# A change to a kernel

A Trainium2 kernel in raw Bass. Each change is traced through the code before it is run; then its result is given, and at the end why.

## The inputs

The reference program's inputs, by name, type and shape:

~~~text
L0_attn_hidden_states: float32 [1, 1024, 512]
L0_attn_qkv_w: float32 [12288, 512]
L0_attn_out_w: float32 [512, 4096]
L0_attn_gate_w: float32 [4096, 512]
L0_attn_norm_w: float32 [4096]
L0_ffn_w1: float32 [1376, 512]
L0_ffn_w3: float32 [1376, 512]
L0_ffn_w2: float32 [512, 1376]
L0_ffn_lora_A1: float32 [16, 512]
L0_ffn_lora_B1: float32 [1376, 16]
L0_ffn_lora_A3: float32 [16, 512]
L0_ffn_lora_B3: float32 [1376, 16]
L0_ffn_lora_A2: float32 [16, 1376]
L0_ffn_lora_B2: float32 [512, 16]
L1_attn_w_qkv: float32 [1536, 512]
L1_attn_q_ln_w: float32 [512]
L1_attn_q_ln_b: float32 [512]
L1_attn_k_ln_w: float32 [512]
L1_attn_k_ln_b: float32 [512]
L1_attn_w_out: float32 [512, 512]
L1_ffn_inter_w: float32 [512, 2048]
L1_ffn_inter_b: float32 [2048]
L1_ffn_output_w: float32 [2048, 512]
L1_ffn_output_b: float32 [512]
~~~

## The kernel

This version passes the check below. Parts that the changes do not touch are left out, as marked.

~~~python
import concourse.bass as bass
from concourse import mybir
from contextlib import ExitStack
F32 = mybir.dt.float32
F32R = mybir.dt.float32r
BF16 = mybir.dt.bfloat16
ALU = mybir.AluOpType
ACT = mybir.ActivationFunctionType
AX = mybir.AxisListType
P = 128
T = 1024
NT = T // P
D = 512
KT = D // P
# ... lines 15 to 18 left out
NG = H0 // G4
# ... lines 20 to 26 left out
WC = 512 + P
# ... lines 28 to 35 left out
F0_EARLY, F0_LATE = range(4), range(4, NT)
A1_EARLY, A1_LATE = range(5), range(5, NT)
F1_EARLY, F1_LATE = range(4), range(4, NT)
XH = 2 * KT * T
EARLY = 3 * KT * D
def split_hi(engine, hi, src):
    return engine.tensor_scalar(hi, src, 1.0, 0.0, ALU.mult, ALU.add)
# ... lines 43 to 45 left out
class Sems:
# ... lines 47 to 54 left out
    def handles(self):
        return list(self._known.values())
def clear(nc, *used):
    numbers = sorted(h.num for sems in used for h in sems.handles())
# ... lines 59 to 63 left out
def release(nc, *used):
    for sems in used:
        for handle in sems.handles():
# ... lines 67 to 71 left out
def ln_vector(nc, dve, s, b, tiles, x_ready=None, after=None):
    ahead = 3
    def stats(i):
        t = tiles[i]
        if x_ready is not None:
            x_ready(t)
        nc.vector.bn_stats(b["stats"][:, t, :], b["x"][:, t, :]).then_inc(s("ln_stats"), 1)
        dve.wait_ge(s("ln_stats"), i + 1)
        nc.vector.bn_aggr(b["meanvar"][:, t, :], b["stats"][:, t, :]).then_inc(s("ln_meanvar"), 1)
    for i in range(min(ahead, len(tiles))):
        stats(i)
    for i, t in enumerate(tiles):
        if i + ahead < len(tiles):
            stats(i + ahead)
        dve.wait_ge(s("ln_hi"), i + 1)
        nc.vector.tensor_tensor(b["xh_l"][:, :, t * P:(t + 1) * P], b["bank"](t).rearrange("p (k q) -> p k q", k=KT),
                                b["xh_h"][:, :, t * P:(t + 1) * P], ALU.subtract).then_inc(s("ln_lo"), 1)
        if after is not None:
            after(t)
# ... lines 91 to 101 left out
def ln_scalar(nc, act, s, b, tiles, after=None):
# ... lines 103 to 117 left out
def ln_tensor(nc, pe, s, b, tiles, some):
    for t in some:
        pe.wait_ge(s("ln_normed"), tiles.index(t) + 1)
# ... lines 121 to 125 left out
    nc.tensor.matmul(out, w_hi, x_hi, start=start, stop=False)
    nc.tensor.matmul(out, w_hi, x_lo, start=False, stop=False)
    return nc.tensor.matmul(out, w_lo, x_hi, start=False, stop=stop)
def f0_split_a(nc, pool, s, top):
    pool.wait_ge(s("la_in"), 16)
    split_hi(nc.gpsimd, top["f0_la_h"][:, :], top["f0_la"][:, :]).then_inc(s("la_hi"), 1)
    pool.wait_ge(s("la_hi"), 1)
    nc.gpsimd.tensor_tensor(top["f0_la_l"][:, :], top["f0_la"][:, :], top["f0_la_h"][:, :], ALU.subtract
                            ).then_inc(s("la_split"), 1)
def f0_split_w(nc, pool, s, top, w, n):
    raw, w_h, w_l = top[f"f0_raw{w}"], top[f"f0_w{w}_h"], top[f"f0_w{w}_l"]
    split_hi(nc.gpsimd, w_h[:, :], raw[:, :]).then_inc(s(f"w{w}_hi"), 1)
# ... lines 138 to 141 left out
    nc.gpsimd.tensor_tensor(w_l[:, :], raw[:, 0:512], w_h[:, 0:512], ALU.subtract).then_inc(s(f"w{w}_split"), 1)
def stage_attention0(nc, top, a):
    x_dram, wpair, wg0, wv, wout, cst_dram, normw_dram = (
        a[n] for n in ("x_in", "a0_wpair", "a0_wg0", "a0_wv", "a0_wout", "a0_cst", "a0_normw"))
    ctx = ExitStack()
    with ctx:
        def sb(name, shape, dt=F32):
            return ctx.enter_context(nc.sbuf_tensor(f"a0_{name}", shape, dt))
        s0 = Sems(nc, "a0_begin", BEGIN)
        s = Sems(nc, "a0")
        s2 = Sems(nc, "a0_next")
        ps = ctx.enter_context(nc.psum_tensor("a0_ps", [P, 8, BANK], F32))
        flat = ps[:, :, :].rearrange("p b c -> p (b c)")
# ... lines 155 to 160 left out
        w_h, w_l = sb("w_h", [P, WP], F32R), sb("w_l", [P, WP], F32R)
        wv_h, wv_l = sb("wv_h", [P, KT, D], F32R), sb("wv_l", [P, KT, D], F32R)
        raw = sb("raw", [P, WP])
# ... lines 164 to 185 left out
        LNB = [ps[:, 4 + i % 4, :] for i in range(NT)]
        b = dict(top, bank=lambda t: LNB[TO.index(t)], xn=th[1][:, :].rearrange("p (a b) -> p a b", a=2))
# ... lines 188 to 194 stand in the diff
        TIMES = {"p1": [(xh_h[:, k, X1], xh_l[:, k, X1]) for k in (0, 1)],
                 "p2": [(xh_h[:, k, X1], xh_l[:, k, X1]) for k in (2, 3)],
# ... lines 197 to 207 left out
        def _(sp):
            def load_pair(g, i):
                h, at = divmod(i, 6)
                sp.wait_ge(s("wx_ready"), 6 * g + i)
                sp.dma_start(raw[:, 0:A11 + 256], wpair[g + h, at, :, 0:512]).then_inc(s("raw_x_in"), 16)
                sp.wait_ge(s("wy_ready"), 6 * g + i)
                sp.dma_start(raw[:, A12:A22 + 256], wpair[g + h, at, :, 512:1024]).then_inc(s("raw_y_in"), 16)
# ... lines 215 to 229 left out
            sp.dma_start(raw[:, 0:A11 + 256], wpair[0, 0, :, 0:512]).then_inc(s("raw_x_in"), 16)
            sp.dma_start(raw[:, A12:A22 + 256], wpair[0, 0, :, 512:1024]).then_inc(s("raw_y_in"), 16)
# ... lines 232 to 290 left out
            sp.wait_ge(s("p4"), 6 * NG - 1)
            sp.dma_start(top["f0_la"][:, :], a["f0_lora_a"]).then_inc(s2("la_in"), 16)
            for w in (1, 3):
                sp.dma_start(top[f"f0_raw{w}"][:, :], a[f"f0_w{w}"][0]).then_inc(s2(f"raw{w}_in"), 16)
# ... lines 295 to 297 left out
        def _(pool):
            nc.gpsimd.memset(top["neg_half"][:, :], -0.5).then_inc(s("pool_const"), 1)
            pool.wait_ge(s("pool_const"), 1)
            def both(to_h, to_l, src, done, hi, n):
                split_hi(nc.gpsimd, to_h, src).then_inc(hi, 1)
                pool.wait_ge(hi, n + 1)
                nc.gpsimd.tensor_tensor(to_l, src, to_h, ALU.subtract).then_inc(done, 1)
            def add_weights(g, i):
# ... lines 306 to 314 left out
                nc.gpsimd.tensor_tensor(raw[:, S2:S2 + 256], raw[:, S1:S1 + 256], raw[:, A11:A11 + 256], ALU.subtract
                                        ).then_inc(s("s2"), 1)
                pool.wait_ge(s("s2"), p + 1)
# ... lines 318 to 497 left out
        def _(dve):
# ... lines 499 to 513 left out
            def differences(t):
# ... lines 515 to 532 left out
                nc.vector.tensor_tensor(t4, one[:, 256:512], t2, ALU.subtract).then_inc(s0("t_made"), 1)
# ... lines 534 to 597 left out
            def add_out(pair, i, units=(UNIT[0], UNIT[1], UNIT[0], UNIT[1])):
                if i == 0 and not (isinstance(pair, int) and pair == 0):
                    dve.wait_ge(s("out_added"), 4 * pair)
                dve.wait_ge(s("out_done"), 4 * pair + i + 1)
                a = acc[:, 2 * i:2 * i + 2, :].rearrange("p a b -> p (a b)")
                nc.vector.tensor_tensor(a, a, units[i], ALU.add).then_inc(s("out_added"), 1)
# ... lines 604 to 669 left out
            def x_out(t):
                if t % 2 == 0:
                    add_out(2 * NG - 1, t // 2, (UNIT[0], UNIT[1], TU, UNIT[0]))
                    dve.wait_ge(s("out_added"), 8 * NG - 3 + t // 2)
                if t == 0:
                    dve.wait_ge(s("rms_ready"), 1)
                    dve.wait_ge(s("x_again_in"), 16)
# ... lines 677 to 683 stand in the diff
                out, at = ps[:, BANKS[name], :], FACTOR[name]
                for k in range(2):
                    w = slice(at + k * P, at + (k + 1) * P)
                    last = mm3(nc, out, w_h[:, w], w_l[:, w], *TIMES[name][k], k == 0, k == 1)
# ... lines 688 to 723 left out
            def output_pair(pair, free):
                pe.wait_ge(s("g_ready"), 2 * pair + 2)
                pe.wait_ge(s("o_ready"), 2 * pair + 2)
                for i in range(4):
                    for wait in (free[0:1], free[1:], [(s("out_added"), 4 * pair + 1)],
# ... lines 729 to 813 left out
            for k in range(KT):
                pe.wait_ge(*((s0("first_v"), 1), (s0("second_v"), 1), (s("wv_ready"), 1), (s("wv_ready"), 2))[k])
                for i in range(2):
                    if k == 0:
                        pe.wait_ge(s0("ln_lo"), i + 1)
# ... lines 819 to 822 left out
            for i in range(2, NT):
# ... lines 824 to 826 left out
                pe.wait_ge(s0("ln_lo"), i + 1)
# ... lines 828 to 847 left out
            for t in range(4):
                if t % 2 == 0:
                    pe.wait_ge(*after_out(8 * NG - 4)[t // 2])
# ... lines 851 to 862 left out
            for t in range(NT):
                if t >= 6:
                    pe.wait_ge(s("out_added"), 8 * NG - 3)
# ... lines 866 to 869 left out
            ln_tensor(nc, pe, s2, b2, F0_EARLY, F0_EARLY)
        release(nc, s0)
    return s, s2
def stage_ffn0(nc, top, a, past):
    w1_dram, w3_dram, w2_dram, lora_b2_dram = (a[n] for n in ("f0_w1", "f0_w3", "f0_w2", "f0_lora_b2"))
    ctx = ExitStack()
    with ctx:
# ... lines 877 to 882 stand in the diff
        LOW = [ps[0:LR, 3, :], ps[0:LR, 5, :]]
# ... lines 884 to 887 left out
        raw = {1: top["f0_raw1"], 3: top["f0_raw3"], 2: sb("raw2", [P, WC])}
        w_h = {w: top[f"f0_w{w}_h"] for w in (1, 3)}
        w_l = {w: top[f"f0_w{w}_l"] for w in (1, 3)}
        a2_st, b2, b2_st = top["f0_a2"], top["f0_b2"], top["f0_b2_st"]
        la_h, la_l = top["f0_la_h"], top["f0_la_l"]
        w2m = sb("w2m", [P, NF0, D])
        w2_h, w2_l = sb("w2_h", [P, 2, D], F32R), sb("w2_l", [P, 2, D], F32R)
        low_st = sb("low_st", [LR, T], F32R)
        silu = sb("silu", [P, 2, BANK])
        g = sb("g", [P, BANK])
        g_h, g_l = sb("g_h", [P, NF0, T], F32R), sb("g_l", [P, NF0, T], F32R)
        x = top["x"]
# ... lines 900 to 909 stand in the diff
                if f >= 2:
                    sp.wait_ge(s("w1_split"), f - 1)
                sp.dma_start(raw[1][:, :], w1_dram[f]).then_inc(s("raw1_in"), 16)
                if f >= 2:
                    sp.wait_ge(s("w3_split"), f - 1)
                sp.dma_start(raw[3][:, :], w3_dram[f]).then_inc(s("raw3_in"), 16)
                sp.wait_ge(s("w2_merged"), f)
                sp.dma_start(raw[2][:, :], w2_dram[f]).then_inc(s("raw2_in"), 16)
            sp.wait_ge(s("h3_done"), 2 * NF0)
            sp.wait_ge(s("delta_done"), NF0)
            sp.dma_start(top["a1_raw"][:, :], a["a1_wqkv"][0]).then_inc(s2("raw_in"), 16)
        @block.gpsimd
        def _(pool):
            def split(w, f):
                pool.wait_ge(s(f"raw{w}_in"), 16 * f)
                pool.wait_ge(s(f"h{w}_done"), 2 * f)
                f0_split_w(nc, pool, s, top, w, f - 1)
            def split_a2(f):
# ... lines 928 to 932 left out
                split_hi(nc.gpsimd, a2_st[:, :], raw[2][:, 512:WC]).then_inc(s("a2_hi"), 1)
                pool.wait_ge(s("a2_hi"), f + 1)
                nc.gpsimd.tensor_tensor(a2_st[LO_S, :], raw[2][LO_S, 512:WC], a2_st[LO_S, :],
                                        ALU.subtract).then_inc(s("a2_split"), 1)
                pool.wait_ge(s("a2_split"), f + 1)
            def split_w2(f):
# ... lines 939 to 941 left out
                split_hi(nc.gpsimd, w2_h[:, f % 2, :], w2m[:, f, :]).then_inc(s("w2_hi"), 1)
# ... lines 943 to 945 left out
            def split_next(k):
                w = slice(k * D, (k + 1) * D)
                if k == 0:
                    pool.wait_ge(s2("raw_in"), 16)
                split_hi(nc.gpsimd, top["a1_w_h"][:, w], top["a1_raw"][:, w]).then_inc(s2("w_hi"), 1)
                pool.wait_ge(s2("w_hi"), k + 1)
                nc.gpsimd.tensor_tensor(top["a1_w_l"][:, w], top["a1_raw"][:, w], top["a1_w_h"][:, w], ALU.subtract
                                        ).then_inc(s2("w_split"), 1)
# ... lines 954 to 956 left out
            split_hi(nc.gpsimd, b2_st[:, :], b2[:, :]).then_inc(s("b2_hi"), 1)
            pool.wait_ge(s("b2_hi"), 1)
            nc.gpsimd.tensor_tensor(b2_st[LO, :], b2[LO, :], b2_st[LO, :], ALU.subtract).then_inc(s("b2_split"), 1)
# ... lines 960 to 974 left out
            pool.wait_ge(s2("w_split"), KT)
# ... lines 976 to 992 left out
        def _(dve):
# ... lines 994 to 1003 left out
            def product(f, half):
# ... lines 1005 to 1014 left out
                nc.vector.tensor_tensor(g_l[:, f, to], g[:, :], g_h[:, f, to], ALU.subtract).then_inc(s("g_split"), 1)
# ... lines 1016 to 1019 left out
            def add_out(t):
                dve.wait_ge(s("out_done"), t + 1)
                nc.vector.tensor_tensor(x[:, t, :], x[:, t, :], OUT[t], ALU.add).then_inc(s("out_added"), 1)
                dve.wait_ge(s("out_added"), t + 1)
            ln_vector(nc, dve, s2, b2nd, A1_EARLY, add_out, lambda t: add_out(t + 3) if t >= 2 else None)
        @block.tensor
        def _(pe):
            def lowered(half):
                if half:
                    pe.wait_ge(s("ln_lo"), 4)
# ... lines 1030 to 1049 left out
            def close_hidden(w, f, half):
# ... lines 1051 to 1053 left out
                nc.tensor.matmul(HID[w][half], w_h[w][0:LR, 512:WC], low_st[:, q], start=False, stop=True
                                 ).then_inc(s(f"h{w}_done"), 1)
            def delta(f):
                pe.wait_ge(s("a2_split"), f + 1)
                pe.wait_ge(s("b2_split"), 1)
                if f:
# ... lines 1060 to 1066 stand in the diff
                if k % 2:
                    ln_tensor(nc, pe, s, b, F0_LATE, (F0_LATE[2 + k // 2],))
# ... lines 1069 to 1099 left out
            for i in range(NT):
                out(NF0 - 2, i)
                out(NF0 - 1, i).then_inc(s("out_done"), 1)
                if i >= 4:
                    ln_tensor(nc, pe, s2, b2nd, A1_EARLY, (i - 4,))
# ... lines 1105 to 1115 stand in the diff
QK = 2 * NT
TURNS = [(m, 8 * c + 4 * half, b) for c, half, m in ((0, 0, 7), (0, 1, 10), (1, 0, 14), (1, 1, 18)) for b in range(KT)]
TURNS = [(m + b // 2, first, b) for m, first, b in TURNS]
AFTER = 3 * NT - 2
PROJ_BANK = [m % PROJ if m < AFTER else m - AFTER for m in range(3 * NT)]
# ... lines 1121 to 1124 left out
QUADS = H1 // 4
PAIRS = H1 // 2
# ... lines 1127 to 1136 left out
def units(m):
    return [u for u, (at, _, _) in enumerate(TURNS) if at == m]
# ... lines 1139 to 1170 left out
MAX_AT = counted()
def paced(g):
    if g == QUADS - 1:
        return [0] * 3 + [1] * 9 + [2] * 12
    items = list(MAX_AT)
    first = MAX_AT[(2 * g + 2, AHEAD)]
    last = MAX_AT[(2 * g + 4, AHEAD)] if g < QUADS - 2 else MAX_AT[("row", 2 * g + 3)] + 1
# ... lines 1178 to 1180 left out
    for _, _, n in STEPS:
        for _ in range(2):
# ... lines 1183 to 1189 stand in the diff
    pr = [on(f"pr{i}", [P, 4, BANK]) for i in (2, 0, 1)]
    on_raw = [on(n, [P, T], F32R) for n in ("K0", "Q0")]
    over_w = ExitStack()
    with over_w:
# ... lines 1194 to 1204 stand in the diff
        M = [ps[:, 4 + i, :] for i in range(3)]
        O = ps[:, 7, :]
# ... lines 1207 to 1213 stand in the diff
        later = sb("later", [P, P])
        identb, laterb = sb("identb", [P, P], BF16), sb("laterb", [P, P], BF16)
# ... lines 1216 to 1223 left out
        with early:
            def over(name, shape, dt=F32):
                return early.enter_context(nc.sbuf_tensor(f"a1_{name}", shape, dt))
            cl = over("cl", [P, R, D])
            full = over("full", [P, 2, BANK])
            xn = over("xn", [P, 2, D])
        on_cl = [sb(n, [P, T], F32R) for n in ("K1", "Q1", "K2", "Q2")]
# ... lines 1231 to 1233 left out
        xh_h, xh_l, raw = top["xh_h"], top["xh_l"], top["a1_raw"]
        raw_slopes = [full[:, :, :].rearrange("p r c -> p (r c)"), cl[:, R - 2:R, :].rearrange("p r c -> p (r c)")]
# ... lines 1236 to 1242 stand in the diff
            return turned["qk"[c] + part][:, feature, t * P:t * P + BANK]
        def score_at(g, n, i):
            return 2 * NS * g + 2 * n + i
        def stack(queue, p, kind, heads=range(2)):
            tiles, parts = ((KTs, ("k_h", "k_l", "k_h")), (QT, ("q_h", "q_h", "q_l")))[kind]
            to, landed = tiles[p % SETS].bitcast(F32), s(f"stack_in{p % SETS}")
            if p < SETS:
                if kind:
                    queue.wait_ge(s("set_clear" if p < 3 else "late_clear"), p % 3 + 1)
                elif p == 0:
                    queue.wait_ge(qs("w_split"), 2 * KT)
                elif p < 3:
                    queue.wait_ge(qs("turned"), 12 if p == 1 else 16)
# ... lines 1256 to 1258 left out
            for h in heads:
                e, r = 2 * p + h, ROWS * h
                block, first = divmod(e * DH1, P)
# ... lines 1262 to 1265 left out
                if kind == 0:
                    queue.dma_start(to[r:r + 2, :], slopes[0].bitcast(F32)[2 * e:2 * e + 2, :]).then_inc(landed, 16)
                    if p < SETS:
                        queue.dma_start(to[r + 2:r + AUG, :], slopes[0].bitcast(F32)[KBASE:KBASE + AUG - 2, :]
                                        ).then_inc(landed, 16)
                else:
                    if p < SETS:
                        queue.dma_start(to[r:r + 2, :], slopes[1].bitcast(F32)[QBASE:QBASE + 2, :]).then_inc(landed, 16)
                    queue.dma_start(to[r + 2:r + 5, :], slopes[1].bitcast(F32)[3 * e:3 * e + 3, :]).then_inc(landed, 16)
        def stacked(p):
# ... lines 1276 to 1281 stand in the diff
                sp.dma_start(raw[:, :], a["a1_wqkv"][c]).then_inc(qs("raw_in"), 16)
                if c == 1:
# ... lines 1284 to 1294 left out
            def max_row(p):
                sp.wait_ge(s("max_taken"), MAX_AT[("row", p)] + 1)
                for h in range(2):
                    row = ROWS * h + MAXROW
                    sp.dma_start(QT[p % SETS][row:row + 1, :].bitcast(F32).rearrange("o (t q) -> o t q", t=NT),
                                 crow[p % 2][NT * h:NT * h + NT, :].bitcast(F32)).then_inc(s(f"max_in{p % SETS}"), 16)
# ... lines 1301 to 1311 left out
            for g in range(QUADS - 1):
                if g:
                    stack_both(2 * g + 4)
                max_row(2 * g + 2)
# ... lines 1316 to 1321 stand in the diff
                pool.wait_ge(qs("raw_in"), 16 * c)
                for k in tiles:
                    w = slice(k * D, (k + 1) * D)
                    split_hi(nc.gpsimd, w_h[c % 2][:, w], raw[:, w]).then_inc(qs("w_hi"), 1)
                    pool.wait_ge(qs("w_hi"), KT * (c - 1) + k + 1)
                    nc.gpsimd.tensor_tensor(w_l[c % 2][:, w], raw[:, w], w_h[c % 2][:, w], ALU.subtract
                                            ).then_inc(qs("w_split"), 1)
            def moments(m):
                r = slice(m % R, m % R + 1)
                pool.wait_ge(qs("stats"), m + 1)
                nc.gpsimd.tensor_scalar(ve[:, r], mv[:, m % R, 1:2], 1.0, EPS, ALU.mult, ALU.add).then_inc(qs("ve"), 1)
                pool.wait_ge(qs("ve"), m + 1)
                nc.gpsimd.tensor_tensor(rs[:, r], ve[:, r], top["neg_half"][:, 0:1], ALU.pow).then_inc(qs("rs"), 1)
                pool.wait_ge(qs("rs"), m + 1)
                nc.gpsimd.tensor_scalar(sh[:, r], mv[:, m % R, 0:1], rs[:, r], -1.0, ALU.mult, ALU.mult
                                        ).then_inc(qs("sh"), 1)
# ... lines 1338 to 1348 left out
            split(1)
            pool.wait_ge(qs("slopes_in"), 32)
# ... lines 1351 to 1373 stand in the diff
            def high(u):
                _, first, feature = TURNS[u]
                c = first // NT
                act.wait_ge(qs("turned"), u + 1)
                if u == 0:
                    act.wait_ge(qs("wb_in"), 16)
                nc.scalar.activation(target(u, "_h"), ps[:, PROJ + u % 2, :], ACT.Identity,
# ... lines 1381 to 1391 left out
            def take_output(g, half):
                act.wait_ge(s("values_done"), NS * g + (4, NS)[half])
                if g:
# ... lines 1395 to 1401 stand in the diff
                    act.wait_ge(qs("sh"), m + 1)
# ... lines 1403 to 1422 left out
        def _(dve):
# ... lines 1424 to 1427 left out
            def whole(u):
                _, first, feature = TURNS[u]
                c = first // NT
                dve.wait_ge(qs("turned_hi"), u + 1)
                if u >= 2:
                    dve.wait_ge(qs("turned_lo"), u - 1)
                nc.vector.tensor_scalar(full[:, u % 2, :], ps[:, PROJ + u % 2, :], wb[:, 2 * c, feature:feature + 1],
                                        wb[:, 2 * c + 1, feature:feature + 1], ALU.mult, ALU.add
                                        ).then_inc(qs("full"), 1)
# ... lines 1437 to 1440 left out
            def clear(i):
# ... lines 1442 to 1447 stand in the diff
                        dve.wait_ge(qs("slopes_round"), 2)
                    if m >= R:
                        dve.wait_ge(qs("turned"), sum(first < m - R + 1 for _, first, _ in TURNS))
# ... lines 1451 to 1454 left out
                    dve.wait_ge(qs("st"), m + 1)
# ... lines 1456 to 1463 stand in the diff
                if m == QK:
                    dve.wait_ge(qs("turned"), 12)
                    clear(1)
            dve.wait_ge(qs("turned"), 16)
# ... lines 1468 to 1471 left out
            def maximum(p, k):
# ... lines 1473 to 1480 left out
                if diagonal:
                    nc.vector.tensor_tensor_reduce(
                        out=masked[:, at % 3, 0:width], in0=M[at % 3][:, 0:width], in1=mask[:, BANK - width:],
                        scale=-1.0, scalar=BIG, op0=ALU.add, op1=ALU.min, accum_out=to).then_inc(s("max_taken"), 1)
                else:
                    nc.vector.tensor_reduce(to, M[at % 3][:, 0:width], AX.X, ALU.max, negate=True
                                            ).then_inc(s("max_taken"), 1)
                if k == NP - 1:
                    dve.wait_ge(s("max_taken"), at + 1)
                    nc.vector.tensor_tensor(mx[p % 2][:, :].rearrange("p (h t) -> p h t", h=2), mx2[p % 2][:, :, :, 0],
                                            mx2[p % 2][:, :, :, 1], ALU.min).then_inc(s("combined"), 1)
            def max_row(p):
                at = MAX_AT[("row", p)]
                dve.wait_ge(s("max_made"), at + 1)
                if p >= 2:
                    dve.wait_ge(s(f"max_in{(p - 2) % SETS}"), 32 * ((p - 2) // SETS + 1))
                nc.vector.tensor_copy(crow[p % 2][:, :], M[at % 3][0:2 * NT, 0:P]).then_inc(s("max_taken"), 1)
            def output(g, half):
# ... lines 1499 to 1501 left out
                if g or half:
                    dve.wait_ge(s("max_taken"), MAX_AT[("out", g, 0) if half else ("out", g - 1, 1)] + 1)
# ... lines 1504 to 1506 left out
                nc.vector.tensor_tensor(to.rearrange("p t (h d) -> p t h d", h=4), rows[:, :, :, 0:DH1],
                                        rsum[:, :, :, :].to_broadcast([P, 4, 4, DH1]), ALU.mult
                                        ).then_inc(s("max_taken"), 1)
# ... lines 1510 to 1541 left out
        def _(pe):
# ... lines 1543 to 1548 left out
            def turn(u):
# ... lines 1550 to 1557 left out
                last.then_inc(qs("turned"), 1)
            def max_bank(at):
                if at >= 3:
                    pe.wait_ge(s("max_taken"), at - 2)
                return M[at % 3]
            def score(g, n, i):
                p = 2 * g + i
                if n == 0:
                    pe.wait_ge(s(f"max_in{p % SETS}"), 32 * (p // SETS + 1))
# ... lines 1567 to 1585 left out
            def piece(p, k):
                at = MAX_AT[(p, k)]
                if k == 0:
                    pe.wait_ge(s(f"stack_in{p % SETS}"), stacked(p))
# ... lines 1590 to 1608 left out
            def values(g, n, part):
                kt, q0, width = STEPS[n]
                whole = kt == 0 or width == P
# ... lines 1612 to 1635 left out
            def maxima(g):
# ... lines 1637 to 1648 left out
                if q < PAIRS:
                    yield max_row(q)
                yield from pieces(q + 1, 2, AHEAD)
# ... lines 1652 to 1659 stand in the diff
                    pe.wait_ge(qs("clipped"), m - PROJ + 1)
                between = units(m)
# ... lines 1662 to 1684 left out
            for g in range(QUADS):
                made, strand = 0, maxima(g)
                for u, upto in enumerate(paced(g)):
# ... lines 1688 to 1694 left out
                    elif g:
# ... lines 1696 to 1700 left out
            values(QUADS - 1, NS - 2, 1)
# ... lines 1702 to 1744 stand in the diff
            for t in F1_EARLY:
                ln_gpsimd(nc, pool, s2, b, F1_EARLY, t)
        @block.scalar
        def _(act):
            for t in range(NT):
                act.wait_ge(s("turned"), t + 1)
                nc.scalar.copy(t_h[:, :, t * P:(t + 1) * P], bank(t)).then_inc(s("hi"), 1)
            ln_scalar(nc, act, s2, b, F1_EARLY)
        @block.vector
        def _(dve):
            for t in range(NT):
                dve.wait_ge(s("hi"), t + 1)
                nc.vector.tensor_tensor(t_l[:, :, t * P:(t + 1) * P], bank(t), t_h[:, :, t * P:(t + 1) * P],
                                        ALU.subtract).then_inc(s("lo"), 1)
            def add_out(t):
                dve.wait_ge(s("out_done"), t + 1)
                nc.vector.tensor_tensor(x[:, t, :], x[:, t, :], ps[:, t, :], ALU.add).then_inc(s("added"), 1)
                dve.wait_ge(s("added"), t + 1)
# ... lines 1763 to 1769 stand in the diff
                last.then_inc(s("turned"), 1)
            def part(t, k):
# ... lines 1772 to 1783 stand in the diff
                if t >= 4:
                    ln_tensor(nc, pe, s2, b, F1_EARLY, (t - 4,))
    return s, s2
def stage_ffn1(nc, top, a, out_dram, past):
    w1_dram, w2_dram, b1_dram, b2_dram = (a[n] for n in ("f1_w1", "f1_w2", "f1_b1", "f1_b2"))
    ctx = ExitStack()
    with ctx:
# ... lines 1791 to 1796 stand in the diff
        xh_h, xh_l = top["xh_h"], top["xh_l"]
        raw, w_h, w_l = top["f1_raw"], top["f1_w_h"], top["f1_w_l"]
        b1 = sb("b1", [P, NF1])
        b2 = sb("b2", [P, D])
        h = sb("h", [P, 2, BANK])
# ... lines 1802 to 1808 stand in the diff
        ORDER = [(0, 0), (1, 0), (0, 1), (1, 1)] + [(f, half) for f in range(2, NF1) for half in range(2)]
        @block.sync
        def _(sp):
# ... lines 1812 to 1819 stand in the diff
                sp.wait_ge(s("out_added"), t + 1)
                sp.dma_start(out_dram[t * P:(t + 1) * P, :], x[:, t, :]).then_inc(s("stored"), 16)
            sp.wait_ge(s("stored"), 16 * NT)
        @block.gpsimd
        def _(pool):
            def split(n):
                pool.wait_ge(s(f"raw_in{n % 2}"), 16 * (n // 2))
                if n < NF1 + 2:
                    pool.wait_ge(s("h_done"), max(2 * n - 2, 3))
                elif n >= NF1 + 2:
                    pool.wait_ge(s("out_step"), n - NF1 - 1)
                f1_split(nc, pool, s, top, n, 2)
            for t in F1_LATE:
                ln_gpsimd(nc, pool, s, b, F1_LATE, t)
            for n in range(2, 2 * NF1):
                split(n)
                if 2 <= n < 2 + NT:
# ... lines 1837 to 1840 left out
                    nc.gpsimd.tensor_tensor(x[:, t, :], x[:, t, :], b2[:, :], ALU.add).then_inc(s("b2_added"), 1)
# ... lines 1842 to 1853 left out
        def _(dve):
# ... lines 1855 to 1863 left out
            for t in range(NT):
                dve.wait_ge(s("out_done"), t + 1)
                nc.vector.tensor_tensor(x[:, t, :], x[:, t, :], ps[:, OUT[t], :], ALU.add).then_inc(s("out_added"), 1)
        @block.tensor
        def _(pe):
            def hidden(n, normed=()):
                f, half = ORDER[n]
                q = half_of(half)
                if f >= 2:
                    pe.wait_ge(s("w_split"), f - 1)
                if n >= 4:
                    pe.wait_ge(s("h_ready"), n - 3)
                for k in range(KT):
                    c = slice(k * P, (k + 1) * P)
                    last = mm3(nc, ps[:, HID[n % 4], :], w_h[:, f % 2, c], w_l[:, f % 2, c], xh_h[:, k, q], xh_l[:, k, q],
                               k == 0, k == KT - 1)
                    if k == KT - 1:
                        last.then_inc(s("h_done"), 1)
# ... lines 1882 to 1887 stand in the diff
            for n in range(2, 2 * NF1):
                hidden(n)
            for f in range(NF1):
                i = (NF1 + f) % 2
                pe.wait_ge(s("w_split"), NF1 + f - 1)
                pe.wait_ge(s("h_split"), 2 * f + 2)
                for t in range(NT):
                    if f == 0 and t >= 4:
                        pe.wait_ge(s("h_ready"), 2 * NF1 - 7 + t)
                    q = slice(t * P, (t + 1) * P)
                    last = mm3(nc, ps[:, OUT[t], :], h_h[:, f, q], h_l[:, f, q], w_h[:, i, :], w_l[:, i, :],
                               f == 0, f == NF1 - 1)
                    if f == NF1 - 1:
# ... lines 1901 to 1908 stand in the diff
        def sb(name, shape, dt=F32):
            return ctx.enter_context(nc.sbuf_tensor(name, shape, dt))
        top = {
            "x": sb("x", [P, NT, D]), "ident": sb("ident", [P, P]),
# ... lines 1913 to 1916 left out
        def under(name, shape, dt=F32):
            return early.enter_context(nc.sbuf_tensor(name, shape, dt))
        under_xh = ExitStack()
        with under_xh:
# ... lines 1921 to 1923 left out
            with early:
# ... lines 1925 to 1930 left out
                top["f0_b2"] = under("f0_b2", [LR, D])
                top["f0_b2_st"] = under("f0_b2_st", [LR, D], F32R)
            early = ExitStack()
            with early:
                top.update({f"a1_w_{n}": under(f"a1_w_{n}0", [P, KT * D], F32R) for n in "hl"})
                top["a1_raw"] = under("a1_raw", [P, KT * D])
            early = ExitStack()
# ... lines 1938 to 1947 stand in the diff
    slope = base ** (np.arange(H0) + 1.0) * (1.0 - 1 / (31 + 1e-05) + 1e-05)
# ... lines 1949 to 1974 left out
def arrange(inputs):
# ... lines 1976 to 1991 left out
    def stacked(w, rows, first=0):
        out = np.zeros((rows, w.shape[1]), np.float32)
        for at in (0, 32, 64):
            out[at + first:at + first + w.shape[0]] = w
        return out
# ... lines 1997 to 2040 left out
~~~

## The check

Each version is built for the chip and then run in the instruction-level simulator with its race detector on. The run must end, and the outputs must be finite and agree with the reference within bounds. A version can fail by a data race, a semaphore race, a deadlock, NaN or inf, wrong values, a read of memory that it has not written, or a refusal by the build. The simulator fills memory that was never written with NaN and refuses most reads of bytes that still belong to an earlier tile. The race detector takes semaphore waits and drains, with what follows from them, as order. Queue order serves between TensorE's matmuls and transposes, except in the row-tile case below; on another engine it does not order a compute instruction's write after an earlier compute instruction's read, whatever the distance. It also counts as data races, when nothing orders them, two engines on one PSUM bank and 32-partition quadrant, reads included; two matmuls from different row tiles of one tiling mode into one bank and quadrant; and two Pool instructions in which different Q7 cores both read or both write the same 16 partitions, the cores being counted from each operand's start partition. A wait on an engine's compute instruction covers its earlier compute instructions. Most reads of SBUF or PSUM bytes last written under another tensor's name are refused, padding included.

## Change 1, to the kernel above

~~~diff
--- before.py
+++ after.py
@@ -188,7 +188,7 @@
         b2 = dict(top, bank=lambda t: ps[:, (6, 7, 2, 3)[t], :], xn=th[1][:, :].rearrange("p (a b) -> p a b", a=2))
         heads_of = lambda ap: ap.rearrange("p (c q) -> p c q", c=NC)
         halves = lambda ap: [ap[:, 0:BANK], ap[:, BANK:T]]
-        block = ctx.enter_context(nc.Block())
+        block = top["block"]
         BANKS = {"p1": 1, "p5": 0, "p6": 2, "p7": 3, "p2": 1, "p3": 2, "p4": 3}
         FACTOR = {"p1": A11, "p6": S2, "p7": S3, "p5": S1, "p2": A12, "p3": S4, "p4": A22}
         X1, X2 = slice(0, BANK), slice(BANK, T)
@@ -677,7 +677,10 @@
                 nc.vector.scalar_tensor_tensor(out=x[:, t, :], in0=acc[:, t, :], scalar=rms[:, t:t + 1],
                                                in1=x_again[:, t, :], op0=ALU.mult, op1=ALU.add).then_inc(s("x_out"), 1)
                 dve.wait_ge(s("x_out"), t + 1)
-            ln_vector(nc, dve, s2, b2, F0_EARLY, x_out, lambda t: x_out(t + 4))
+            def x_out_late(t):
+                for late in ((4,), (5,), (), (6, 7))[t]:
+                    x_out(late)
+            ln_vector(nc, dve, s2, b2, F0_EARLY, x_out, x_out_late)
         @block.tensor
         def _(pe):
             def product(name):
@@ -877,6 +880,7 @@
         def sb(name, shape, dt=F32):
             return ctx.enter_context(nc.sbuf_tensor(f"f0_{name}", shape, dt))
         s = Sems(nc, "f0")
+        of_a0, ahead = past
         ps = ctx.enter_context(nc.psum_tensor("f0_ps", [P, 8, BANK], F32))
         HID = {1: [ps[:, 0, :], ps[:, 1, :]], 3: [ps[:, 2, :], ps[:, 3, :]]}
         DELTA = ps[:, 4, :]
@@ -900,10 +904,12 @@
         s2 = Sems(nc, "f0_next")
         b = dict(top, bank=lambda t: ps[:, t, :], xn=silu)
         b2nd = dict(b, bank=lambda t: OUT[t])
-        block = ctx.enter_context(nc.Block())
+        block = top["block"]
         half_of = lambda half: slice(half * BANK, (half + 1) * BANK)
         @block.sync
         def _(sp):
+            sp.wait_ge(ahead("w3_split"), 1)
+            sp.wait_ge(ahead("w1_split"), 1)
             sp.dma_start(b2[:, :], lora_b2_dram).then_inc(s("b2_in"), 16)
             sp.dma_start(raw[2][:, :], w2_dram[0]).then_inc(s("raw2_in"), 16)
             for f in range(1, NF0):
@@ -1060,7 +1066,12 @@
                     pe.wait_ge(s("w2_merged"), f)
                 nc.tensor.matmul(DELTA, a2_st[0:LR, :], b2_st[:, :], start=True, stop=True
                                  ).then_inc(s("delta_done"), 1)
+            pe.wait_ge(ahead("la_split"), 1)
+            pe.wait_ge(ahead("ln_lo"), len(F0_EARLY))
             lowered(0)
+            pe.wait_ge(of_a0("out_added"), 8 * NG)
+            pe.wait_ge(ahead("w1_split"), 1)
+            pe.wait_ge(ahead("w3_split"), 1)
             ln_tensor(nc, pe, s, b, F0_LATE, F0_LATE[0:2])
             for k in range(KT):
                 hidden_part(1, 0, k)
@@ -1105,11 +1116,11 @@
             ln_tensor(nc, pe, s2, b2nd, A1_EARLY, (4,))
         release(nc, *past)
     return s, s2
-def stage_attention1(nc, top, a):
+def stage_attention1(nc, top, a, past):
     ctx = ExitStack()
     with ctx:
-        attn, heads = attention1_heads(nc, top, ctx, a)
-        out = attention1_out(nc, top, attn, a["a1_wout"], a["f1_w1"])
+        attn, weights, heads = attention1_heads(nc, top, ctx, a, past)
+        out = attention1_out(nc, top, attn, weights, a["f1_w1"], heads)
     return heads + out
 R = 8
 PROJ = 6
@@ -1183,7 +1194,7 @@
             now += 2 * n + 100
             upto.append(sum(sum(worth[:i]) * length < now * sum(worth) for i in range(len(worth))))
     return upto
-def attention1_heads(nc, top, outer, a):
+def attention1_heads(nc, top, outer, a, past):
     def on(name, shape, dt=F32):
         return outer.enter_context(nc.sbuf_tensor(f"a1_{name}", shape, dt))
     on_xh = [on(n, [P, T], F32R) for n in ("K3", "Q3", "K4", "Q4", "K5", "Q5")]
@@ -1194,11 +1205,13 @@
         w_h, w_l = [[top[f"a1_w_{n}"], over_w.enter_context(nc.sbuf_tensor(f"a1_w_{n}1", [P, KT * D], F32R))]
                     for n in "hl"]
     attn = outer.enter_context(nc.sbuf_tensor("a1_attn", [P, NT, D], F32))
+    turned = {n: on(n, [P, KT, T], F32R) for n in ("k_h", "k_l", "q_h", "q_l")}
     ctx = ExitStack()
     with ctx:
         def sb(name, shape, dt=F32):
             return ctx.enter_context(nc.sbuf_tensor(f"a1_{name}", shape, dt))
         qs = Sems(nc, "a1h_qkv")
+        of_f0, ahead = past
         s = Sems(nc, "a1h")
         ps = ctx.enter_context(nc.psum_tensor("a1_ps", [P, 8, BANK], F32))
         S = [ps[:, 2 * i:2 * i + 2, :] for i in range(2)]
@@ -1207,7 +1220,8 @@
         V1 = DH1 + 1
         SETS, SLOTS = 6, 3
         KBASE, QBASE = 2 * H1, 3 * H1
-        turned = {n: sb(n, [P, KT, T], F32R) for n in ("q_h", "q_l", "k_h", "k_l")}
+        flat = {n: turned[n][:, :, :].rearrange("p k t -> p (k t)") for n in ("k_h", "k_l")}
+        out_h, out_l, out_raw = flat["k_h"][:, 0:KT * D], flat["k_h"][:, KT * D:2 * KT * D], flat["k_l"][:, 0:KT * D]
         v1 = sb("v1", [P, NT, H1, DH1 + 1])
         slopes = sb("kslope", [P, T], F32R), sb("qslope", [P, T], F32R)
         mask = sb("mask", [P, BANK])
@@ -1236,7 +1250,7 @@
         b = dict(top, bank=lambda t: ps[:, t, :], xn=xn)
         ident = top["ident"]
         by_head = lambda ap: ap.rearrange("p (h d) -> p h d", h=H1)
-        block = ctx.enter_context(nc.Block())
+        block = top["block"]
         def target(u, part):
             _, first, feature = TURNS[u]
             c, t = first // NT, first % NT
@@ -1276,6 +1290,8 @@
             return 320 + 256 * (p // SETS)
         @block.sync
         def _(sp):
+            sp.wait_ge(of_f0("out_added"), NT)
+            sp.wait_ge(ahead("w_split"), KT)
             for c in (1, 2):
                 if c == 2:
                     sp.wait_ge(qs("w_split"), KT)
@@ -1316,6 +1332,11 @@
                 if g:
                     stack_both(2 * g + 5)
                 max_row(2 * g + 3)
+            for p in (PAIRS - 2, PAIRS - 1):
+                sp.wait_ge(s(f"stack_in{p % SETS}"), stacked(p))
+            for k in range(KT):
+                w = slice(k * D, (k + 1) * D)
+                sp.dma_start(out_raw[:, w].bitcast(F32), a["a1_wout"][:, w]).then_inc(s(f"out_raw_in{k}"), 16)
         @block.gpsimd
         def _(pool):
             def split(c, tiles=range(KT)):
@@ -1351,23 +1372,34 @@
             for i in range(2):
                 split_hi(nc.gpsimd, slopes[i][:, :], raw_slopes[i]).then_inc(qs("slopes_round"), 1)
             for m in range(QK):
-                moments(m)
                 for u in units(m):
                     low(u)
-                if m in (9, 11, 12, 13):
-                    if m == 9:
+                moments(m)
+                if m in (8, 9, 11, 12):
+                    if m == 8:
                         pool.wait_ge(qs("proj_done"), NT)
-                    split(2, ((9, 11, 12, 13).index(m),))
+                    split(2, ((8, 9, 11, 12).index(m),))
             for m in range(QK, 3 * NT):
                 for u in units(m):
                     low(u)
             pool.wait_ge(qs("proj_done"), 3 * NT)
             for i in range(3, SETS):
                 nc.gpsimd.memset(QT[i].bitcast(F32)[:, :], 0.0).then_inc(s("late_clear"), 1)
+            def split_out(k):
+                w = slice(k * D, (k + 1) * D)
+                pool.wait_ge(s(f"out_raw_in{k}"), 16)
+                split_hi(nc.gpsimd, out_h[:, w], out_raw[:, w].bitcast(F32)).then_inc(s("out_hi"), 1)
+                pool.wait_ge(s("out_hi"), k + 1)
+                nc.gpsimd.tensor_tensor(out_l[:, w], out_raw[:, w].bitcast(F32), out_h[:, w], ALU.subtract
+                                        ).then_inc(s("out_split"), 1)
             for g in range(QUADS):
                 for n in (0, 1, 2, 3, 8, 9, 10, 11):
                     for i in range(2):
                         select(g, n, i)
+                    if g == QUADS - 1 and n == 3:
+                        for k in range(KT):
+                            split_out(k)
+            pool.wait_ge(s("out_split"), KT)
         @block.scalar
         def _(act):
             ln_scalar(nc, act, qs, b, A1_LATE)
@@ -1395,7 +1427,7 @@
                     act.wait_ge(s("max_made"), MAX_AT[("out", g - 1, half)] + 1)
                 nc.scalar.copy(osb[half][:, :], O).then_inc(s("o_taken"), 1)
             for m in range(3 * NT):
-                for u in units(m):
+                for u in units(m + 2):
                     high(u)
                 if m < QK:
                     r = m % R
@@ -1442,6 +1474,8 @@
                 nc.vector.memset(QT[i].bitcast(F32)[:, :], 0.0).then_inc(s("set_clear"), 1)
             for m in range(AFTER):
                 r = m % R
+                for u in units(m):
+                    whole(u)
                 if m < QK:
                     dve.wait_ge(qs("proj_done"), m + 1)
                     if m == R - 2:
@@ -1456,8 +1490,6 @@
                     nc.vector.bn_aggr(mv[:, r, :], st[:, r, :]).then_inc(qs("stats"), 1)
                 else:
                     take_v(m)
-                for u in units(m):
-                    whole(u)
                 if m == QK - 1:
                     dve.wait_ge(qs("w_split"), 2 * KT)
                     clear(0)
@@ -1652,8 +1684,14 @@
             for m in range(AFTER):
                 if 2 <= m < 2 + len(A1_LATE):
                     ln_tensor(nc, pe, qs, b, A1_LATE, (A1_LATE[m - 2],))
+                if m == 0:
+                    pe.wait_ge(ahead("w_split"), KT)
                 if m in A1_LATE:
                     pe.wait_ge(qs("ln_lo"), A1_LATE.index(m) + 1)
+                elif m in A1_EARLY:
+                    pe.wait_ge(ahead("ln_lo"), min(m + 4, len(A1_EARLY)))
+                if 2 <= m < PROJ:
+                    pe.wait_ge(of_f0("out_added"), min(m + 4, NT))
                 if m >= NT:
                     pe.wait_ge(qs("w_split"), KT * (m // NT))
                 if m >= PROJ:
@@ -1702,43 +1740,34 @@
             for i in range(2):
                 values(QUADS - 1, NS - 1, i)
             output(QUADS - 1, 1)
-    return attn, (qs, s)
+    return attn, (out_h, out_l), (qs, s)
 def f1_split(nc, pool, s, top, n, first):
     i = n % 2
     split_hi(nc.gpsimd, top["f1_w_h"][:, i, :], top["f1_raw"][:, i, :]).then_inc(s("w_hi"), 1)
     pool.wait_ge(s("w_hi"), n - first + 1)
     nc.gpsimd.tensor_tensor(top["f1_w_l"][:, i, :], top["f1_raw"][:, i, :], top["f1_w_h"][:, i, :], ALU.subtract
                             ).then_inc(s("w_split"), 1)
-def attention1_out(nc, top, attn, w_dram, w1_dram):
+def attention1_out(nc, top, attn, weights, w1_dram, past):
     ctx = ExitStack()
     with ctx:
         def sb(name, shape, dt=F32):
             return ctx.enter_context(nc.sbuf_tensor(f"a1o_{name}", shape, dt))
         s = Sems(nc, "a1o")
+        of_heads = past[1]
         ps = ctx.enter_context(nc.psum_tensor("a1o_ps", [P, 8, BANK], F32))
         t_h, t_l = sb("t_h", [P, KT, T], F32R), sb("t_l", [P, KT, T], F32R)
-        raw = sb("raw", [P, KT * D])
-        w_h, w_l = sb("w_h", [P, KT * D], F32R), sb("w_l", [P, KT * D], F32R)
+        w_h, w_l = weights
         x = top["x"]
         s2 = Sems(nc, "a1o_next")
         b = dict(top, bank=lambda t: ps[:, t, :], xn=sb("xn", [P, 2, D]))
-        block = ctx.enter_context(nc.Block())
+        block = top["block"]
         bank = lambda t: ps[:, t, :].rearrange("p (k q) -> p k q", k=KT)
         @block.sync
         def _(sp):
-            for k in range(KT):
-                w = slice(k * D, (k + 1) * D)
-                sp.dma_start(raw[:, w], w_dram[:, w]).then_inc(s(f"raw_in{k}"), 16)
             for i in range(2):
                 sp.dma_start(top["f1_raw"][:, i, :], w1_dram[i]).then_inc(s2(f"raw_in{i}"), 16)
         @block.gpsimd
         def _(pool):
-            for k in range(KT):
-                w = slice(k * D, (k + 1) * D)
-                pool.wait_ge(s(f"raw_in{k}"), 16)
-                split_hi(nc.gpsimd, w_h[:, w], raw[:, w]).then_inc(s("w_hi"), 1)
-                pool.wait_ge(s("w_hi"), k + 1)
-                nc.gpsimd.tensor_tensor(w_l[:, w], raw[:, w], w_h[:, w], ALU.subtract).then_inc(s("w_split"), 1)
             for i in range(2):
                 pool.wait_ge(s2(f"raw_in{i}"), 16)
                 f1_split(nc, pool, s2, top, i, 0)
@@ -1763,7 +1792,10 @@
             ln_vector(nc, dve, s2, b, F1_EARLY, add_out, lambda t: add_out(t + 4))
         @block.tensor
         def _(pe):
+            pe.wait_ge(of_heads("out_split"), KT)
             for t in range(NT):
+                if t in (0, 4):
+                    pe.wait_ge(of_heads("max_taken"), MAX_AT[("out", QUADS - 1, t // 4)] + 1)
                 for k in range(KT):
                     last = nc.tensor.transpose(ps[:, t, k * P:(k + 1) * P], attn[:, t, k * P:(k + 1) * P],
                                                top["ident"][:, :])
@@ -1772,12 +1804,10 @@
                 q, w = slice(t * P, (t + 1) * P), slice(k * D, (k + 1) * D)
                 return mm3(nc, ps[:, t, :], t_h[:, k, q], t_l[:, k, q], w_h[:, w], w_l[:, w], k == 0, k == KT - 1)
             for k in range(2):
-                pe.wait_ge(s("w_split"), k + 1)
                 for t in range(NT):
                     if k == 0:
                         pe.wait_ge(s("lo"), t + 1)
                     part(t, k)
-            pe.wait_ge(s("w_split"), KT)
             for t in range(NT):
                 part(t, 2)
                 part(t, 3).then_inc(s("out_done"), 1)
@@ -1791,6 +1821,7 @@
         def sb(name, shape, dt=F32):
             return ctx.enter_context(nc.sbuf_tensor(f"f1_{name}", shape, dt))
         s = Sems(nc, "f1")
+        of_out, ahead = past[-2:]
         ps = ctx.enter_context(nc.psum_tensor("f1_ps", [P, 8, BANK], F32))
         sb("under_xh", [P, XH])
         sb("under_early", [P, 6, 512])
@@ -1802,7 +1833,7 @@
         h_h, h_l = sb("h_h", [P, NF1, T], F32R), sb("h_l", [P, NF1, T], F32R)
         x = top["x"]
         b = dict(top, bank=lambda t: ps[:, t, :], xn=h)
-        block = ctx.enter_context(nc.Block())
+        block = top["block"]
         HID = [0, 1, 2, 3]
         OUT = [4, 5, 6, 7, 0, 1, 2, 3]
         half_of = lambda half: slice(half * BANK, (half + 1) * BANK)
@@ -1812,8 +1843,11 @@
             for n in range(2, 2 * NF1):
                 if n >= 4:
                     sp.wait_ge(s("w_split"), n - 3)
+                else:
+                    sp.wait_ge(ahead("w_split"), n - 1)
                 sp.dma_start(raw[:, n % 2, :], w1_dram[n] if n < NF1 else w2_dram[n - NF1]).then_inc(s(f"raw_in{n % 2}"), 16)
                 if n == 3:
+                    sp.wait_ge(of_out("added"), NT)
                     sp.dma_start(b1[:, :], b1_dram).then_inc(s("b_in"), 16)
                     sp.dma_start(b2[:, :], b2_dram.to_broadcast([P, D])).then_inc(s("b_in"), 16)
             for t in range(NT):
@@ -1882,6 +1916,8 @@
                     for at, t in normed:
                         if at == k:
                             ln_tensor(nc, pe, s, b, F1_LATE, (t,))
+            pe.wait_ge(ahead("ln_lo"), len(F1_EARLY))
+            pe.wait_ge(ahead("w_split"), 2)
             hidden(0, [(2, F1_LATE[0]), (3, F1_LATE[1])])
             hidden(1, [(0, F1_LATE[2]), (1, F1_LATE[3])])
             pe.wait_ge(s("ln_lo"), len(F1_LATE))
@@ -1901,8 +1937,7 @@
                         last.then_inc(s("out_done"), 1)
                 if f < NF1 - 1:
                     last.then_inc(s("out_step"), 1)
-    nc.clear_and_free_semaphores(s.handles())
-    nc.all_engine_barrier()
+    return s
 def program(nc, a, out):
     ctx = ExitStack()
     with ctx:
@@ -1938,10 +1973,14 @@
             with early:
                 top["f1_raw"] = under("f1_raw", [P, 2, 512])
                 top.update({f"f1_w_{n}": under(f"f1_w_{n}", [P, 2, 512], F32R) for n in "hl"})
-        of_attention0 = stage_attention0(nc, top, a)
-        of_ffn0 = stage_ffn0(nc, top, a, of_attention0)
-        of_attention1 = stage_attention1(nc, top, a)
-        stage_ffn1(nc, top, a, out, of_ffn0 + of_attention1)
+        with nc.Block() as block:
+            top["block"] = block
+            of_attention0 = stage_attention0(nc, top, a)
+            of_ffn0 = stage_ffn0(nc, top, a, of_attention0)
+            of_attention1 = stage_attention1(nc, top, a, of_ffn0)
+            of_ffn1 = stage_ffn1(nc, top, a, out, of_ffn0 + of_attention1)
+        nc.clear_and_free_semaphores(of_ffn1.handles())
+        nc.all_engine_barrier()
 def decays():
     import numpy as np
     base = 1.0 / 2.0 ** (8.0 / H0)
~~~

### Trace

1. Inventory, in the diff's order.
- a0: `block = top["block"]`. `x_out_late` re-spaces tiles 4 to 7.
- f0: `of_a0, ahead = past`, the shared block, two SP waits, and PE waits on `la_split`, `ln_lo`, `out_added`, `w1_split`, `w3_split`.
- a1 heads: `turned` moves to the outer context with k first; `out_h`, `out_l`, `out_raw` are views of k_h and k_l; the block is shared. SP gains two waits at the start, and two waits plus four DMAs at the end.
- a1 heads, Pool: moments and low swap, split(2) moves to m = 8, 9, 11, 12, `split_out` is new. ACT `high` runs two steps earlier, DVE `whole` moves up, PE gains waits.
- a1 out: `raw`, `w_h`, `w_l`, their DMAs and their splits go; PE waits on `out_split` and `max_taken`.
- ffn1: waits on SP and PE. One Block now encloses all stages, and the final clear moves to `program`.

2. a0's tail. ln_vector calls after(0..3), so `((4,), (5,), (), (6, 7))` calls x_out 4, 5, 6, 7 in that order. add_out(2) runs at t=4 and add_out(3) at t=6. No call is lost, and `out_added` still ends at 8*NG.

3. f0's PE entry. `lowered(0)` writes bank 3, which held F0_EARLY tile 3 by `(6, 7, 2, 3)[t]`. `ahead("ln_lo")` >= 4 covers DVE's last read there. The other banks wait for `out_added` 8*NG, covering every output add.

4. f0's SP. b2, raw2 and `raw[1]` are loaded after Pool's w3 and w1 splits. `raw[1]` f=1 therefore follows the split that read f=0. The address of raw2 depends on lines left out, so its overlap with a0 buffers that DVE still reads stays undecided.

5. a1's PE entry, PSUM. m=0 waits ln_lo 4 and m=1 waits 5; m=2, 3, 4 wait out_added 6, 7, 8. These fit OUT[m+3] being bank m, though the OUT line is left out. m=5 is in A1_LATE and waits qs ln_lo 1, which also frees bank 5 from tile 5's transpose. No conflict can be shown.

6. Reuse of k_h and k_l. Each is KT*T = 4096 elements; out_h is 0:2048 and out_l 2048:4096 of k_h, out_raw 0:2048 of k_l. Could an unfinished stack DMA still read them? SP waits `stack_in` for the last two pairs. For earlier pairs `max_row` waited `max_taken` at ("row", p); that row follows PE's pieces, which wait `stack_in{p % SETS}`. Reads are finished. `split_out` then waits its own `out_raw_in{k}`, so the new weights are written, under the k tensors' names, before PE's `out_split` wait passes.

7. Pool's final work in the heads: split_out runs at g = QUADS-1, n = 3, then selects 8 to 11 follow, then `pool.wait_ge(s("out_split"), KT)`. SP can issue out_raw without needing those selects, so this is no cycle.

8. a1 out, SP. Its body is now only `sp.dma_start(top["f1_raw"][:, i, :], w1_dram[i])` for i = 0, 1, with no wait. The previous barrier used to put this after the whole heads stage. Whose bytes are these?

9. Layout after the `top` tensors, base B, per partition. xh_h and xh_l take XH = 2*4*1024 fp32 = 32 KiB. The three `early` stacks each begin after them: a1_w_h, a1_w_l, a1_raw at 32, 40, 48 KiB; f1_raw at 32..36, f1_w_h and f1_w_l within 36..44. ffn1 confirms this by reserving `under_xh` [P, XH] and then `under_early` [P, 6, 512], 12 KiB.

10. The heads allocate over the same bytes once those stacks close. on_xh is six 4 KiB tensors, B+0..24. `pr` is `[on(f"pr{i}", [P, 4, BANK]) for i in (2, 0, 1)]`, 8 KiB each: pr2 at 24..32, pr0 at 32..40, pr1 at 40..48. K0 and Q0 fill 48..56, matching a1_raw's end. So f1_raw lies in pr0, f1_w_h in pr0, and f1_w_l in pr1.

11. Do pr0's users finish before SP reaches that DMA? SP's last waits are `max_row(PAIRS - 1)`, that is `max_taken` at ("row", PAIRS-1), and `stack_in` of the last two pairs. The row maximum goes into QT for pair PAIRS-1, and `score(g, n, i)` at n == 0 waits `max_in` for that pair. Hence the last quad's scores for that pair come after SP's last `max_row` DMA, and their exponentials and `values(QUADS - 1, NS - 1, i)` later still. The three `pr` buffers, by their shape [P, 4, BANK], serve those steps; the exact lines are left out. SP waits for the four out_raw loads nowhere either, and has no wait on ACT's or PE's last quad.

12. The DMA can therefore land in pr0 while ACT writes or PE reads it. Waits and drains, with what follows from them, are the ordering; for a DMA that depends on an earlier DMA, the Trainium skill's DMA page too has the issuing engine wait before it issues the dependent one. Here none exists between the heads' last use of pr and the f1_raw write.

13. Pool repeats it. After `out_split`, Pool waits only `s2("raw_in{i}")` and `f1_split` writes f1_w_h (pr0) and f1_w_l (pr1). Pool's last selects precede the remaining values on PE, and Pool waits on no PE semaphore after them. PE's new `max_taken` wait guards attn reads, not these bytes.

14. ffn1. SP n=2, 3 wait `ahead("w_split")` 1 and 2, protecting f1_raw slots. b1 and b2 wait `of_out("added")` NT. PE waits ln_lo and w_split 2. These close their places.

15. Weighing. The unguarded f1_raw DMA over pr0, followed by Pool's splits over pr0 and pr1, is open on every schedule, since nothing orders SP after the last quad. Values could also be spoiled, or a read of foreign-named bytes refused, but the unordered accesses are the fault itself. Raw2's location and the semaphore release lines remain unseen. The forecast is a data race in SBUF.

Verdict before the run: it fails with a data race (chance of passing: 9 in 100).

### Result

The version failed with a data race.

~~~text
RaceCondition: Single-core race (core 0)
WRITE(f1_raw) without proper synchronization with prior op READ(a1_pr0) which is PE instruction #7470, but this WRITE is only synchronized with PE instructions through #7463. The current op is SDMA packets on HWDGE queue of SP (qSPDynamicHW) engines 0,1,2,3,4,5,6,7,8,9,10,11,12,13,14,15 (#538 on engine 0).
Prior Instruction I-11738 :  PE Matmult wait:S[a1h_selected]>=110 out=[dt.float32@a1_ps_set+3840:[[4096, 17], [1, 128]]] in=[dt.float32@a1_pr0_set:[[2048, 128], [1, 128]], dt.float32@a1_v1_set+3672:[[4352, 128], [1, 17]]] start_tensor_calc=False stop_tensor_calc=False tile_size=(128, 32) tile_position=(0, 0) 
Current Instruction I-11948 :  SP DMACopy out=[dt.float32@f1_raw_set:[[1024, 128], [1, 512]]] in=[dt.float32@in_f1_w1_set:[[512, 128], [1, 512]]] queue=qSPDynamicHW mode=Copy oob_is_err=True cce_op=AluOpType.bypass single_packet=False ant_dge_precooked=True  update:S[a1o_next_raw_in0]+=16
~~~

## Trying a fix

Steps 11 and 12 found it: instruction 7470 is the last quad's matmul reading `a1_pr0`; SP's `f1_raw` write is ordered only through 7463. SP needs a wait after PE's final `values`; `max_taken` at `("out", QUADS - 1, 1)` gives it and, through `raw_in`, cures step 13.

~~~diff
--- before.py
+++ after.py
@@ -1765,4 +1765,5 @@
         @block.sync
         def _(sp):
+            sp.wait_ge(of_heads("max_taken"), MAX_AT[("out", QUADS - 1, 1)] + 1)
             for i in range(2):
                 sp.dma_start(top["f1_raw"][:, i, :], w1_dram[i]).then_inc(s2(f"raw_in{i}"), 16)
~~~

DVE's last output likely waits for PE's transposes, which follow every `values` call, so the count covers PE's reads and, behind them, the writes of `pr`. PE already waits for the same count, and DVE's output needs nothing from SP afterwards, so no cycle is seen. The main risk is a hidden race: `t_l` may lie over small head buffers that DVE's half 1 still reads while tiles 0 to 3 run. Chance of passing: 77 in 100.

The patched version failed with a data race.

~~~text
RaceCondition: Single-core race (core 0)
WRITE(a1o_t_l) without proper synchronization with prior op READ(a1_rsum) which is DVE instruction #1825, but this WRITE is only synchronized with DVE instructions through #1824.
Prior Instruction I-9134 : DVE TensorTensor wait:S[a1h_rsum_ready]>=16 out=[dt.float32@a1_attn_set+2496:[[4096, 128], [512, 4], [1, 64]]] in=[dt.float32@a1_ps_set+2560:[[4096, 128], [32, 16], [1, 16]], dt.float32@a1_rsum_set:[[16, 128], [1, 16], [0, 16]]] op=AluOpType.mult  update:S[a1h_max_taken]++1
Current Instruction I-12030 : DVE TensorTensor wait:S[a1o_hi]>=4 out=[dt.float32r@a1o_t_l_set+384:[[4096, 128], [1024, 4], [1, 128]]] in=[dt.float32@a1o_ps_set+1536:[[4096, 128], [1, 512]], dt.float32r@a1o_t_h_set+384:[[4096, 128], [1024, 4], [1, 128]]] op=AluOpType.subtract  update:S[a1o_lo]++1
~~~

### A second try, on top of the first

The first cause held and its fault is gone; the run now shows the one that it hid. DVE instruction 1825, the second half's product into `a1_attn`, reads `a1_rsum`. The subtraction behind `a1o_hi` >= 4, tile 3, writes `t_l` over those bytes, ordered only through 1824. PE waits for the last `max_taken` count at `t` = 4; for tiles 0 to 3 it waits for half 0 alone, so `turned` and `hi` carry no more. Queue order does not place a DVE write after an earlier DVE read, and the change's shared block removed the boundary that did. DVE needs a wait on its own last count before the first `t_l` write. Delaying PE's transposes until that count would also do, but would give up the overlap.

~~~diff
--- before.py
+++ after.py
@@ -1783,4 +1783,5 @@
         @block.vector
         def _(dve):
+            dve.wait_ge(of_heads("max_taken"), MAX_AT[("out", QUADS - 1, 1)] + 1)
             for t in range(NT):
                 dve.wait_ge(s("hi"), t + 1)
~~~

The awaited increment belongs to instruction 1825 itself, so the wait covers its read of `rsum` and every earlier DVE access. It adds no cycle, because that instruction stands ahead of the wait in DVE's own order. ACT's `t_h` fits inside `v1`, by 4096 elements against 4352, and PE's last reads of `v1` precede its transposes. What remains is the rest of a1 out and ffn1, neither yet reached by a run, and the left-out semaphore clearing. Chance of passing: 80 in 100.

The patched version passed the check.

The pass confirms both waits together; neither race remains. No run tested the DVE wait without SP's, and the patched version was not run on a chip. It cures the faults and gives up the overlap of the `f1_raw` load with the heads' end. For the race within DVE the wait meets the check's rule; no run shows that a chip would meet that race. In the first try "the last quad's matmul" is false: `v1` offset 3672 names head 24, so quad `QUADS - 2`. Its DVE order rested on left-out lines.

## Why change 1 failed

The check's own rule decides both faults: waits, drains and what follows from them are order. So an issuing queue needs a wait that leads back to the last reader where that is another engine's compute instruction, and a DVE write over another tensor's bytes needs a wait or an explicit drain after an earlier DVE read of them. Until the change, the end of the heads' own Block stood between these lines and the heads' work; its internals are not printed.

The Trainium skill's architecture overview also says that the engines run independently, so a chip could load weights over probabilities still being read.

The trace in hindsight. The forecast was right for the fault that stopped the run. Steps 8 to 12 decided it: the unguarded load, the layout, and SP's last waits. Recounted, `under_early` takes 6*512*4 bytes = 12 KiB, and each `pr` buffer 8 KiB.

Step 11 guessed the users of `pr`, those lines being left out, and looked to the last quad; the read that the message names belongs to the quad before it. Step 13's splits by Pool are covered in the patched version by SP's wait, through `raw_in`. Raw2's placement in step 4 rested on left-out lines; the messages do not name it, and the passing run reports no race there.

The trace missed the second fault. Step 13 saw that PE's new `max_taken` wait guards the reads of `attn`, but no step asked which head buffers `t_h` and `t_l` cover, or what DVE's last output still reads there.

To carry over. When per-stage Blocks are merged into one, take the DMAs and the compute writes of each next stage, find which earlier tensors held their destination bytes, and check that the issuing queue itself is ordered, by waits or drains, directly or through a chain of them, after their last reads and writes, even where these ran on the same engine, unless queue order serves there, as it does between TensorE instructions outside row tiles and for a DMA write after an earlier read on one ring; a wait on another engine covers them only if the issuing queue waits on something that follows that wait.
